# A change to a kernel

A Trainium2 kernel in raw Bass. Each change is traced through the code before it is run; then its result is given, and at the end why.

## The inputs

From the reference program:

~~~python
kernel_name = 'mk_lm_tower_d1_tok_ids1024_r4_fa41df'
~~~

The reference program's inputs, by name, type and shape:

~~~text
x: int32 [16, 256]
L0_tok_emb: float32 [8000, 256]
L0_tok_w_q: float32 [256, 256]
L0_tok_w_k: float32 [256, 256]
L0_tok_w_v: float32 [256, 256]
L0_tok_pos_enc: float32 [512, 256]
L0_attn_ln_w: float32 [256]
L0_attn_ln_b: float32 [256]
L0_attn_in_proj_w: float32 [1288, 256]
L0_attn_conv_w: float32 [768, 4]
L0_attn_conv_b: float32 [768]
L0_attn_dt_bias: float32 [8]
L0_attn_A_log: float32 [8]
L0_attn_D: float32 [8]
L0_attn_norm_w: float32 [512]
L0_attn_out_proj_w: float32 [256, 512]
L0_ffn_w_router: float32 [256, 8]
L0_ffn_w1: float32 [8, 256, 1024]
L0_ffn_w2: float32 [8, 1024, 256]
L0_ffn_bias: float32 [1, 1, 256]
~~~

## The kernel

This version passes the check below. Parts that the changes do not touch are left out, as marked.

~~~python
import concourse.bass as bass
from concourse import mybir
from contextlib import ExitStack
F32 = mybir.dt.float32
F32R = mybir.dt.float32r
BF16 = mybir.dt.bfloat16
I32 = mybir.dt.int32
U32 = mybir.dt.uint32
ALU = mybir.AluOpType
ACT = mybir.ActivationFunctionType
AX = mybir.AxisListType
P = 128
EPS = 1e-5
LOG_TERMS = [2 * c for c in (0.1401222997817208, 0.13999570405708373, 0.20010849539480854, 0.333332065661304)]
class Turn:
    def __init__(self, reg, shift=0):
        self.reg, self.shift = reg, shift
    def value(self, factor, rest):
        return self.reg * factor + (self.shift * factor + rest)
# ... lines 20 to 24 left out
    def now(self, r, p, step=None):
        step = self.steps if step is None else step
        return r.value(2 * self.steps, self.credit - 2 * self.steps + p * self.steps + step)
# ... lines 28 to 35 left out
    def now(self, r, p):
        return r.value(self.per_turn, self.credit)
# ... lines 38 to 40 left out
class Chain:
# ... lines 42 to 44 left out
    def mark(self, ins):
        self.count += 1
        ins.then_inc(self.sem, 1)
        return self.count
    def wait(self, count=None):
# ... lines 50 to 69 left out
def lm_block(nc, tokens, emb, w_qT, w_kT, w_v, pos_encT, ln_w, ln_b, in_wT, conv_w, conv_b, dt_bias, A_log,
# ... lines 71 to 74 left out
    KD = DM // P
    L = 2 * P
    NB = T // L
    PAIRS = NB // 2
    DI = out_wT.shape[0]
# ... lines 80 to 86 left out
    NE = w_router.shape[2]
# ... lines 88 to 94 left out
    ROW = slots_dram.shape[1]
    C_W0, C_E0, C_TOK = DM, DM + 2, DM + 3
    assert (L, KD, MC, NS, TAPS) == (256, 2, 6, 128, 4) and NH * P == 1024 and NE == 8 and HD * NH == 4 * P
    FRONT_LINKS, BACK_LINKS, RESIDUAL_LINKS, ROUTING_LINKS, MOE_LINKS, N_EARLY, N_SMALL = 29, 4, 4, 14, 4, 2, 10
    with ExitStack() as ctx:
# ... lines 100 to 103 left out
        def signal(name, steps=1, credit=0):
            return Signal(sem(name), steps, credit)
# ... lines 106 to 118 left out
        first = ExitStack()
        fb = lambda name, shape, dt=F32: sb(name, shape, dt, first)
# ... lines 121 to 173 left out
        across = pair("across", [P, P])
        skip_diag = fb("skip_diag", [P, KI, P])
        xdec = pair("xdec", [P, DI])
        h2 = pair("h2", [P, KD, DM])
        hb = pair("hb", [P, KD, DM])
        rows = pair("rows", [P, KD, ROW])
        v2T = pair("v2T", [P, KD, L])
        nmax = pair("nmax", [P, KD]); rsum = pair("rsum", [P, KD]); rinv = pair("rinv", [P, KD])
        stats = pair("stats", [P, KD, 6]); mv = pair("mv", [P, KD, 2])
        lnv = pair("lnv", [P, 2, KD]); lnr = pair("lnr", [P, 2, KD]); lnm = pair("lnm", [P, KD])
        hu_s = pair("hu_s", [P, KD]); shift = pair("shift", [P, 2, KD])
# ... lines 185 to 198 left out
        first.close()
# ... lines 200 to 218 left out
        bank = [[ctx.enter_context(nc.psum_tensor(f"bank{p}{i}", [P, 512], F32)) for i in range(4)]
# ... lines 220 to 235 left out
        s_diag = sem("s_diag")
        s_wqk = sem("s_wqk")
        s_template = sem("s_template")
        s_fill = sem("s_fill")
        s_dump = sem("s_dump")
        idx_ready = signal("idx_ready", 1, 2)
        gathered = dma_signal("gathered", 16 * KD, 16 * KD)
        xT_psum = signal("xT_psum"); xT_ready = signal("xT_ready")
        tT_psum = signal("tT_psum"); v_psum = signal("v_psum"); tT_ready = signal("tT_ready")
# ... lines 245 to 251 stand in the diff
        dty_ready = signal("dty_ready"); dtn_ready = signal("dtn_ready"); dtw_ready = signal("dtw_ready"); a_ready = signal("a_ready")
        seg_in = signal("seg_in", 2)
        z_psum = signal("z_psum", 2); sz_ready = signal("sz_ready", 2)
        btg_psum = signal("btg_psum"); bs_ready = signal("bs_ready"); gm_ready = signal("gm_ready")
        xs_psum = signal("xs_psum", 2); xs_ready = signal("xs_ready", 2); xdt_ready = signal("xdt_ready", 2)
        seg_psum = signal("seg_psum", 4); decay_ready = signal("decay_ready", 4)
        edec_ready = signal("edec_ready"); xdec_ready = signal("xdec_ready")
        m_ready = [signal(f"m{c}_ready") for c in range(KD)]; skip_ready = signal("skip_ready", 2)
        yd_psum = signal("yd_psum", 2); yo_psum = signal("yo_psum")
        y_ready = signal("y_ready", 2); ss_ready = signal("ss_ready")
        yT_psum = signal("yT_psum", 2); yT_ready = signal("yT_ready", 2)
        msq_ready = signal("msq_ready"); rms_ready = signal("rms_ready")
        out_psum = signal("out_psum"); h2_ready = signal("h2_ready", 1, 2)
        lv2_ready = signal("lv2_ready"); lr2_ready = signal("lr2_ready")
        nm2_ready = signal("nm2_ready"); v2_ready = signal("v2_ready"); hb_ready = signal("hb_ready")
        hb_stored = dma_signal("hb_stored", 16, 16)
        v2T_psum = signal("v2T_psum"); v2T_ready = signal("v2T_ready")
        logit_psum = signal("logit_psum"); lg_ready = signal("lg_ready"); le_ready = signal("le_ready")
        ohs_ready = signal("ohs_ready"); pos_psum = signal("pos_psum"); pos_taken = signal("pos_taken"); slot_ready = signal("slot_ready", 1, 2)
        scattered = dma_signal("scattered", 64)
        rows_free = signal("rows_free", 1, 2)
        row_info = signal("row_info"); tok_next = signal("tok_next", 1, 2)
# ... lines 274 to 298 left out
        H_BANKS, Y0, CHUNKS = 4, 2 * JS, KF
        CHUNK = 2 * KD * FF // CHUNKS
        def run_experts(loop, turn):
            with loop(1, NE // 2) as r:
                turn(r, False)
            turn(NE // 2, True)
        def bc(ap, shape):
            return ap.to_broadcast(shape)
        GROUPS = (2, 0, 1)
        XBC_BANK, Z_BANK, SEG_BANK = (2, 0, 3), (2, 0), (1, 3, 0, 2)
# ... lines 309 to 316 stand in the diff
        y_bank = bank[1][2:4]
        block = ctx.enter_context(nc.Block(no_gpsimd_drain=True))
        @block.sync
        def _(sp):
            sp.dma_start(tok_all[:, 0:N_TILES], tokens).then_inc(s_tok, 16)
            sp.dma_start(wqk_in[:, 0, :, :], w_qT.rearrange("(k p) n -> p k n", p=P)).then_inc(s_qk, 16)
            sp.dma_start(wqk_in[:, 1, :, :], w_kT.rearrange("(k p) n -> p k n", p=P)).then_inc(s_qk, 16)
            sp.dma_start(posT[:, :, :], pos_encT).then_inc(s_early, 16)
            sp.dma_start(wv[:, :, :], w_v.rearrange("(k p) n -> p k n", p=P)).then_inc(s_early, 16)
            sp.wait_ge(gathered[0], gathered.per_turn)
# ... lines 327 to 329 left out
            small = [
                (lnw[:, :], ln_w), (lnb[:, :], ln_b), (alog[:, :], bc(A_log, [P, NH])), (nw[:, :], norm_w),
                (dtb[:, :], bc(dt_bias, [P, NH])), (cw[:, :, :], conv_w), (cb[:, :], conv_b),
                (dskip[:, :], bc(D_skip, [P, NH])), (wr[:, :, :], w_router), (bias_b[:, :], bc(bias, [P, DM])),
            ]
            assert len(small) == N_SMALL
            for dst, src in small:
                sp.dma_start(dst, src).then_inc(s_small, 16)
# ... lines 338 to 341 left out
            sp.dma_start(slots_dram.rearrange("(n p) c -> p n c", p=P),
                         zero_row[:, :].unsqueeze(1).to_broadcast([P, NSLOT // P, ROW])).then_inc(s_fill, 16)
            sp.dma_start(out[T:T + CAP, :].rearrange("(j p) n -> p j n", p=P),
                         zero_row[:, 0:DM].unsqueeze(1).to_broadcast([P, JS, DM])).then_inc(s_dump, 16)
# ... lines 346 to 392 left out
        def _(pool):
# ... lines 394 to 445 left out
            def scale_w_out():
                pool.wait_ge(s_wout, 16)
                pool.wait_ge(s_small, 16 * N_SMALL)
                g.tensor_tensor(w_out[:, :, :], w_out[:, :, :], bc(nw[:, :].unsqueeze(2), [P, KI, DM]), ALU.mult)\
                    .then_inc(w_out_ready, 1)
            def gather_next(r, p):
                hold(pool, xT_psum[p], xT_psum.now(r, p))
                hold(pool, gathered[p], gathered.before(r, p))
                take_tokens(p, r.value(2 * KD, KD * p))
                hold(pool, idx_ready[p], idx_ready.now(r, p))
                gather(p)
            def norm_roots(r, p):
                pool.wait_ge(lnv_ready[p], lnv_ready.now(r, p))
                g.tensor_tensor(lnr[p][:, :, :].rearrange("p a c -> p (a c)"),
# ... lines 460 to 466 stand in the diff
                for part, a_part in ((seg_hi, a_hi), (seg_lo, a_lo)):
                    ins = g.tensor_tensor(part[p][:, c, :, :], bc(tri[:, :].unsqueeze(1), [P, NH, P]),
                                          bc(a_part[p][:, c, :].unsqueeze(2).bitcast(F32), [P, NH, P]), ALU.mult)
                ins.then_inc(seg_in[p], 1)
            def decayed_x(r, p):
                pool.wait_ge(edec_ready[p], edec_ready.now(r, p))
                pool.wait_ge(xdt_ready[p], xdt_ready.now(r, p, 1))
                g.tensor_tensor(xdec[p][:, :].rearrange("p (h d) -> p h d", h=NH),
                                xdt[p][:, 0, :].rearrange("p (h d) -> p h d", h=NH),
                                bc(edec[p][:, :].unsqueeze(2), [P, NH, HD]), ALU.mult).then_inc(xdec_ready[p], 1)
            def skip_x(r, p, c):
                pool.wait_ge(xs_ready[p], xs_ready.now(r, p, c + 1))
                g.tensor_tensor(xs[p][:, c, :].rearrange("p (h d) -> p h d", h=NH),
                                xs[p][:, c, :].rearrange("p (h d) -> p h d", h=NH),
                                bc(dskip[:, :].unsqueeze(2), [P, NH, HD]), ALU.mult).then_inc(skip_ready[p], 1)
            def skip_matrices():
                g.tensor_tensor(skip_diag[:, :, :].rearrange("p m (j d) -> p m j d", j=2),
                                bc(ident[:, :].rearrange("p (j d) -> p j d", j=2).unsqueeze(1), [P, KI, 2, HD]),
                                bc(dskip[:, :].rearrange("p (m j) -> p m j", j=2).unsqueeze(3), [P, KI, 2, HD]),
# ... lines 486 to 494 left out
            def with_bias(r, p):
                pool.wait_ge(hb_stored[p], hb_stored.before(r, p))
                pool.wait_ge(h2_ready[p], h2_ready.now(r, p))
                g.tensor_tensor(hb[p][:, :, :], h2[p][:, :, :], bc(bias_b[:, :].unsqueeze(1), [P, KD, DM]),
                                ALU.add).then_inc(hb_ready[p], 1)
            def describe_rows(t, p):
                hold(pool, tok_next[p], tok_next.now(t, p, 0))
                hold(pool, ohs_ready[p], ohs_ready.now(t, p))
                g.tensor_copy(rows[p][:, :, C_TOK].bitcast(I32), tok_iota[:, :])
                g.tensor_copy(rows[p][:, :, C_E0], topf[p][:, :, 0])
                g.tensor_tensor(rows[p][:, :, C_W0:C_W0 + 2], top[p][:, :, 0:2],
                                bc(linv[p][:, :].unsqueeze(2), [P, KD, 2]), ALU.mult).then_inc(row_info[p], 1)
                g.tensor_tensor(tok_iota[:, :], tok_iota[:, :], tok_step[:, :], ALU.add).then_inc(tok_next[p], 1)
            def scatter_rows(t, p):
# ... lines 509 to 511 left out
                for c in range(KD):
                    for k in range(2):
                        g.indirect_dma_start(
                            slots_dram, bass.IndirectOffsetOnAxis(ap=slot[p][:, 2 * c + k:2 * c + k + 1], axis=0),
                            rows[p][:, c, :], None, bounds_check=NSLOT - 1, oob_is_err=False)\
# ... lines 517 to 520 left out
            def half(p, f, b, t, nf, final=False):
                q = 1 - p
                if not f:
                    if b:
                        second_root(t, p)
                        pool.wait_ge(y_ready[q], y_ready.now(b, q, 1))
                        with_bias(Turn(b.reg, b.shift - 1), q)
# ... lines 528 to 597 left out
            def experts(r, last):
                add_results(r * 2 - 1, 0)
                if last:
# ... lines 601 to 607 left out
        def _(act):
# ... lines 609 to 612 left out
            def copy(dst, src, signal_, func=ACT.Copy, **kw):
                sc.activation(dst, src, func, **kw).then_inc(signal_, 1)
            def flat(t):
                return t.rearrange("p a b -> p (a b)")
            def query_side(r, p):
                act.wait_ge(tT_psum[p], tT_psum.now(r, p))
                copy(flat(tT[p][:, :, :]), bank[p][1][:, :], tT_ready[p])
            def score_exps(r, p):
                act.wait_ge(nmax_ready[p], nmax_ready.now(r, p))
                for c in range(KD):
                    ins = sc.activation(probs[p][:, c, :], bank[p][3][:, c * L:(c + 1) * L], ACT.Exp,
# ... lines 624 to 630 stand in the diff
                ins.then_inc(hn_ready[p], 1)
            def norm_2(t, p):
                act.wait_ge(nm2_ready[p], nm2_ready.now(t, p))
                act.wait_ge(rows_free[p], rows_free.before(t, p))
                for c in range(KD):
                    ins = sc.activation(rows[p][:, c, 0:DM], h2[p][:, c, :], ACT.Identity,
# ... lines 637 to 642 stand in the diff
                ins.then_inc(hu_ready[p], 1)
            def mixer_input(r, p):
                act.wait_ge(hnT_psum[p], hnT_psum.now(r, p))
                for dst in (hT_hi, hT):
                    for k in range(KD):
                        ins = sc.activation(dst[p][:, k, :], bank[p][1][:, k * L:(k + 1) * L], ACT.Identity,
                                            scale=lnw[:, k:k + 1], bias=lnb[:, k:k + 1])
                ins.then_inc(hT_ready[p], 1)
            def dt_exp(r, p):
# ... lines 652 to 671 left out
            def state_copy(r, p):
                act.wait_ge(btg_psum[p], btg_psum.now(r, p))
                sc.activation(across[p][:, :], bank[1 - p][3][:, 0:P], ACT.Copy)
# ... lines 675 to 678 left out
            def state_inputs(r, p):
                act.wait_ge(btg_psum[p], btg_psum.now(r, p))
                sc.activation(across[p][:, :], bank[p][3][:, 0:P], ACT.Copy)
# ... lines 682 to 690 left out
            def decayed_x(r, p):
                act.wait_ge(edec_ready[p], edec_ready.now(r, p))
                act.wait_ge(xdt_ready[p], xdt_ready.now(r, p, 1))
                for h in range(NH):
                    at = slice(h * HD, (h + 1) * HD)
                    ins = sc.activation(xdec[p][:, at], xdt[p][:, 0, at], ACT.Copy, scale=edec[p][:, h:h + 1])
# ... lines 697 to 712 left out
            def transposed_rows(t, p):
                act.wait_ge(v2T_psum[p], v2T_psum.now(t, p))
                copy(flat(v2T[p][:, :, :]), bank[p][2][:, :], v2T_ready[p])
# ... lines 716 to 802 left out
            def experts(r, last):
                for g in range(2 * NG):
                    for m in range(KF):
# ... lines 806 to 812 left out
                        if g % NG == NG - 1 and not (last and g // NG):
                            high_weights(r * 2 + g // NG, 1 - g // NG, m)
                    if last and g == 2 * NG - 2:
# ... lines 816 to 826 left out
        def _(dve):
# ... lines 828 to 830 left out
            def heads(t):
                return t.rearrange("p (h d) -> p h d", h=NH)
            prep = Chain(dve, s_prep, 0)
            dve.wait_ge(s_tok, 16)
            prep.mark(vc.tensor_scalar(tok_neg[:, :], tok_all[:, 0:N_TILES], 0.0, float(VOCAB), ALU.is_lt, ALU.mult))
            prep.wait()
            prep.mark(vc.tensor_tensor(tok_neg[:, :], tok_neg[:, :], tok_all[:, 0:N_TILES], ALU.add))
# ... lines 838 to 850 left out
            def half(p, f, b, t, nf, final=False):
                front = Chain(dve, front_chain, FRONT_LINKS, f, p)
                back = Chain(dve, back_chain, BACK_LINKS, b, 1 - p)
                routing = Chain(dve, routing_chain, ROUTING_LINKS, t, p)
                def norm_stats(ch, p, src, st6, mean_var):
                    for c in range(KD):
                        last = ch.mark(vc.bn_stats(st6[:, c, :], src[:, c, :]))
                    hold(dve, ch.sem, ch.value(last))
                    for c in range(KD):
                        last = ch.mark(vc.bn_aggr(mean_var[:, c, :], st6[:, c, :]))
# ... lines 861 to 865 left out
                def scale_v(r, p):
                    dve.wait_ge(probs_ready[p], probs_ready.now(r, p))
                    front.mark(vc.reciprocal(rinv[p][:, :], rsum[p][:, :]))
                    front.wait()
                    dve.wait_ge(v_psum[p], v_psum.now(r, p))
                    vc.tensor_tensor(v[p][:, :, :], bank[p][2][:, :].rearrange("p (c d) -> p c d", c=KD),
                                     bc(rinv[p][:, :].unsqueeze(2), [P, KD, DM]), ALU.mult).then_inc(v_ready[p], 1)
                def norm_1(r, p):
                    dve.wait_ge(o_psum[p], o_psum.now(r, p))
                    norm_stats(front, p, bank[p][0][:, :].rearrange("p (c d) -> p c d", c=KD), stats[p], mv[p])
                    vc.tensor_scalar(lnm[p][:, :], mv[p][:, :, 0], -1.0, None, ALU.mult)
# ... lines 877 to 883 left out
                def dt_in(r, p):
                    dve.wait_ge(dt_psum[p], dt_psum.now(r, p))
                    vc.tensor_tensor(dty[p][:, :, :], bank[p][1][:, 0:KD * NH].rearrange("p (c h) -> p c h", c=KD),
                                     bc(dtb[:, :].unsqueeze(1), [P, KD, NH]), ALU.add).then_inc(dty_ready[p], 1)
                def softplus(r, p, n):
# ... lines 889 to 893 left out
                    elif n <= terms + 8:
                        front.wait(softplus.last)
# ... lines 896 to 912 left out
                    elif n == terms + 6:
                        ins = vc.tensor_tensor(a_[p][:, :, :], dt_[p][:, :, :], bc(neg_a[:, :].unsqueeze(1), [P, KD, NH]),
# ... lines 915 to 920 left out
                    if n < terms + 8:
                        softplus.last = front.mark(ins)
                def conv(r, p, i):
# ... lines 924 to 926 left out
                    for back in range(1, TAPS):
                        for h in range(2):
# ... lines 929 to 931 left out
                            ins = vc.scalar_tensor_tensor(
                                out=xc[p][:, m, back:], in0=bank[p][XBC_BANK[i]][:, h * L:(h + 1) * L - back],
                                scalar=cw[:, m, TAPS - 1 - back:TAPS - back], in1=xc[p][:, m, back:],
                                op0=ALU.mult, op1=ALU.add)
                            if back < TAPS - 1:
                                done[h] = front.mark(ins)
                            elif h == 1:
                                ins.then_inc(conv_done[p], 1)
                            if i < 2:
                                softplus(r, p, 2 * (TAPS - 1) * i + 2 * (back - 1) + h)
                    if i == 1:
                        softplus(r, p, 4 * (TAPS - 1))
                def segment_inputs(r, p, part, a_part):
                    dve.wait_ge(a_ready[p], a_ready.now(r, p))
                    dve.wait_ge(seg_in[p], seg_in.now(r, p, 1))
                    ins = vc.tensor_tensor(part[p][:, 1, :, :], bc(tri[:, :].unsqueeze(1), [P, NH, P]),
                                           bc(a_part[p][:, 1, :].unsqueeze(2).bitcast(F32), [P, NH, P]), ALU.mult)
                    if part is seg_lo:
                        ins.then_inc(seg_in[p], 1)
                def mask_scores(r, p, where):
                    dve.wait_ge(bs_ready[p], bs_ready.now(r, p))
                    vc.tensor_tensor(gm[p][:, :, :], bank[where][3][:, P:3 * P].rearrange("p (c l) -> p c l", c=KD),
                                     bc(tri[:, :].unsqueeze(1), [P, KD, P]), ALU.mult).then_inc(gm_ready[p], 1)
                def times_dt_early(r, p, c):
                    dve.wait_ge(xs_psum[p], xs_psum.now(r, p, c + 1))
                    vc.tensor_tensor(heads(xdt[p][:, c, :]), heads(bank[(p, 1 - p)[c]][2][:, :]),
                                     bc(dt_[p][:, c, :].unsqueeze(2), [P, NH, HD]), ALU.mult).then_inc(xdt_ready[p], 1)
                def times_dt(r, p, c):
                    dve.wait_ge(xs_ready[p], xs_ready.now(r, p, c + 1))
                    vc.tensor_tensor(heads(xdt[p][:, c, :]), heads(bank[p][XS_BANK[c]][:, :]),
                                     bc(dt_[p][:, c, :].unsqueeze(2), [P, NH, HD]), ALU.mult).then_inc(xdt_ready[p], 1)
                def decay_scores(r, p, c):
                    dve.wait_ge(decay_ready[p], decay_ready.now(r, p, 2 * c + 2))
                    dve.wait_ge(edec_ready[p], edec_ready.now(r, p))
                    dve.wait_ge(gm_ready[p], gm_ready.now(r, p))
                    vc.tensor_tensor(seg[p][:, c, :, :], seg[p][:, c, :, :], bc(gm[p][:, c, :].unsqueeze(1), [P, NH, P]),
                                     ALU.mult).then_inc(m_ready[c][p], 1)
                def gated(r, p, c, last):
                    dve.wait_ge(sz_ready[p], sz_ready.now(r, p, c + 1))
                    back.wait(last)
                    vc.tensor_tensor(y[p][:, c, :], y[p][:, c, :], sz[p][:, c, :], ALU.mult).then_inc(y_ready[p], 1)
                def first_y(r, p):
                    dve.wait_ge(yd_psum[p], yd_psum.now(r, p, 1))
                    dve.wait_ge(skip_ready[p], skip_ready.now(r, p, 1))
                    own = back.mark(vc.tensor_tensor(y[p][:, 0, :], bank[p][YD_BANK[0]][:, :], xs[p][:, 0, :], ALU.add))
                    gated(r, p, 0, own)
                def carried_y(r, p):
                    dve.wait_ge(yo_psum[p], yo_psum.now(r, p))
                    carried_y.last = back.mark(vc.tensor_tensor(heads(y[p][:, 1, :]), heads(bank[p][3][:, :]),
                                                                bc(ea[p][:, :].unsqueeze(2), [P, NH, HD]), ALU.mult))
                def second_y(r, p):
                    back.wait(carried_y.last)
                    dve.wait_ge(skip_ready[p], skip_ready.now(r, p, 2))
                    back.mark(vc.tensor_tensor(y[p][:, 1, :], y[p][:, 1, :], xs[p][:, 1, :], ALU.add))
                    back.wait()
                    dve.wait_ge(yd_psum[p], yd_psum.now(r, p))
                    own = back.mark(vc.tensor_tensor(y[p][:, 1, :], bank[p][YD_BANK[1]][:, :], y[p][:, 1, :], ALU.add))
                    gated(r, p, 1, own)
                def last_y(r, p):
                    dve.wait_ge(yd_psum[p], yd_psum.now(r, p, 1))
# ... lines 992 to 997 stand in the diff
                    gated(r, p, 1, own)
                def mean_square(r, p):
                    dve.wait_ge(ss_ready[p], ss_ready.now(r, p))
                    vc.tensor_scalar(msq[p][:, :], ss[p][:, :], 1.0 / DI, EPS, ALU.mult, ALU.add)\
                        .then_inc(msq_ready[p], 1)
                def residual_sum(r, p, where):
                    dve.wait_ge(out_psum[p], out_psum.now(r, p))
                    dve.wait_ge(rms_ready[p], rms_ready.now(r, p))
                    dve.wait_ge(hu_ready[p], hu_ready.now(r, p))
                    for c in range(KD):
                        ins = vc.scalar_tensor_tensor(out=h2[p][:, c, :], in0=bank[where][0][:, c * DM:(c + 1) * DM],
                                                      scalar=rms[p][:, c:c + 1], in1=hu[p][:, c, :],
                                                      op0=ALU.mult, op1=ALU.add)
                    ins.then_inc(h2_ready[p], 1)
                def residual_norm(r, p):
                    own = Chain(dve, residual_chain, RESIDUAL_LINKS, r, p)
                    hold(dve, h2_ready[p], h2_ready.now(r, p))
                    norm_stats(own, p, h2[p], stats2[p], mv2[p])
                    vc.tensor_scalar(lm2[p][:, :], mv2[p][:, :, 0], -1.0, None, ALU.mult)
                    vc.tensor_scalar(lv2[p][:, :], mv2[p][:, :, 1], EPS, None, ALU.add).then_inc(lv2_ready[p], 1)
                    own.close()
                def residual(r, p, where):
                    residual_sum(r, p, where)
                    residual_norm(r, p)
                def router_in(t, p):
                    dve.wait_ge(logit_psum[p], logit_psum.now(t, p))
                    logits = bank[p][3][:, 0:KD * NE].rearrange("p (c e) -> p c e", c=KD)
                    routing.mark(vc.tensor_reduce(lmax[p][:, :], logits, AX.X, ALU.max, negate=True))
                    routing.wait()
                    vc.tensor_tensor(lg[p][:, :, :], logits, bc(lmax[p][:, :].unsqueeze(2), [P, KD, NE]), ALU.add)\
                        .then_inc(lg_ready[p], 1)
                def router_top(t, p):
                    dve.wait_ge(le_ready[p], le_ready.now(t, p))
                    summed = routing.mark(vc.tensor_reduce(lsum[p][:, :], le[p][:, :, :], AX.X, ALU.add))
                    for c in range(KD):
                        last = routing.mark(vc.max(top[p][:, c, :], le[p][:, c, :]))
                    routing.wait(summed)
                    routing.mark(vc.reciprocal(linv[p][:, :], lsum[p][:, :]))
                    hold(dve, routing.sem, routing.value(last))
                    for c in range(KD):
                        routing.mark(vc.max_index(topi[p][:, c, :], top[p][:, c, :], le[p][:, c, :]))
                    routing.wait()
                    routing.mark(vc.tensor_copy(topf[p][:, :, :], topi[p][:, :, 0:2]))
                    routing.wait()
                    routing.mark(vc.tensor_tensor(oh[p][:, :, :, :].rearrange("p c k e -> p (c k) e"),
                                             bc(e_iota[:, :].unsqueeze(1), [P, 2 * KD, NE]),
                                             bc(flat(topf[p][:, :, :]).unsqueeze(2), [P, 2 * KD, NE]), ALU.is_equal))
# ... lines 1045 to 1047 left out
                def slots_of(t, p):
                    dve.wait_ge(pos_psum[p], pos_psum.now(t, p))
                    dve.wait_ge(slot_ready[p], slot_ready.before(t, p))
                    vc.tensor_tensor(ohp[p][:, :, :, :], oh[p][:, :, :, :],
                                     bc(bank[p][3][:, CHOICES:CHOICES + KD * NE].rearrange("p (c e) -> p c e", c=KD)
                                        .unsqueeze(2), [P, KD, 2, NE]), ALU.mult).then_inc(pos_taken[p], 1)
                    dve.wait_ge(pos_taken[p], pos_taken.now(t, p))
                    summed = routing.mark(vc.tensor_reduce(
# ... lines 1056 to 1059 left out
                    kept = routing.mark(vc.tensor_scalar(valid[p][:, :], offs[p][:, :], float(CAP), None, ALU.is_lt))
                    routing.wait(kept)
                    placed = routing.mark(vc.scalar_tensor_tensor(out=sl[p][:, :], in0=sl[p][:, :],
# ... lines 1063 to 1066 left out
                def describe_rows(t, p):
                    dve.wait_ge(tok_next[1 - p], tok_next.now(t, 1 - p))
                    dve.wait_ge(ohs_ready[p], ohs_ready.now(t, p))
                    vc.tensor_copy(rows[p][:, :, C_TOK].bitcast(I32), tok_iota[:, :])
                    vc.tensor_copy(rows[p][:, :, C_E0], topf[p][:, :, 0])
                    vc.tensor_tensor(rows[p][:, :, C_W0:C_W0 + 2], top[p][:, :, 0:2],
                                     bc(linv[p][:, :].unsqueeze(2), [P, KD, 2]), ALU.mult).then_inc(row_info[p], 1)
                def with_bias(r, p):
                    dve.wait_ge(hb_stored[p], hb_stored.before(r, p))
                    vc.tensor_tensor(hb[p][:, :, :], h2[p][:, :, :], bc(bias_b[:, :].unsqueeze(1), [P, KD, DM]),
                                     ALU.add).then_inc(hb_ready[p], 1)
                def count_choices(p):
                    for c in range(KD):
                        routing.mark(vc.tensor_tensor(oh_sum[:, :], oh_sum[:, :], ohs[p][:, c, :], ALU.add))
                        routing.wait()
                q = 1 - p
                if b and not f:
                    residual(t, p, p)
                    mask_scores(b, q, p)
                    segment_inputs(b, q, seg_hi, a_hi)
                    times_dt_early(b, q, 0)
                    segment_inputs(b, q, seg_lo, a_lo)
# ... lines 1089 to 1099 stand in the diff
                    routing.close()
                    return
                if f:
                    query_max(f, p)
                if b:
                    mask_scores(b, q, q)
                if f:
                    scale_v(f, p)
                if b:
                    times_dt(b, q, 0)
# ... lines 1110 to 1112 left out
                if f and not b:
                    dve.wait_ge(s_small, 16 * N_SMALL)
                    dve.wait_ge(s_nega, 1)
                    prep.mark(vc.tensor_scalar(neg_a[:, :], neg_a[:, :], -1.0, None, ALU.mult))
                    prep.wait()
                if t:
                    router_in(t, p)
                if b:
                    times_dt(b, q, 1)
                if b:
                    decay_scores(b, q, 1)
                if t:
                    router_top(t, p)
                if b:
                    carried_y(b, q)
                    first_y(b, q)
                if f:
                    split_hT(f, p)
                if b:
                    second_y(b, q)
                if f:
                    dt_in(f, p)
                if not f:
                    describe_rows(t, p)
                if t:
                    slots_of(t, p)
                if not f:
                    with_bias(t, p)
# ... lines 1141 to 1152 left out
                if b and nf:
                    residual(b, q, q)
                if f:
                    front.close()
                if b:
                    back.close()
# ... lines 1159 to 1165 left out
            prep.mark(vc.memset(e_now[:, :], 0.0))
# ... lines 1167 to 1176 left out
            def experts(r, last):
                def slot_infos(e, q):
# ... lines 1179 to 1183 left out
                    ch.mark(vc.tensor_scalar(is_first[q][:, :], xe[q][:, :, C_E0], e_now[:, :], None, ALU.is_equal))
                    ch.wait()
                    ch.mark(vc.tensor_tensor(wd[q][:, :], wd[q][:, :], is_first[q][:, :], ALU.mult))
# ... lines 1187 to 1189 left out
                    ch.mark(vc.scalar_tensor_tensor(out=unfilled[q][:, :], in0=xe[q][:, :, C_TOK].bitcast(I32),
                                                    scalar=float(T), in1=spare_row[:, :], op0=ALU.is_ge, op1=ALU.mult))
                    ch.wait()
                    ch.mark(vc.tensor_tensor(tok_slot[q][:, :], xe[q][:, :, C_TOK].bitcast(I32), unfilled[q][:, :],
# ... lines 1194 to 1212 left out
                def weigh(g):
                    q, half = g // NG, g % NG
                    for n in range(2 if last and g == 2 * NG - 2 else 4):
                        if half == NG - 1 and n >= 2 and not (last and q):
                            low_weights(r * 2 + q, 1 - q, n - 2, (w1_split, w2_split)[n - 2])
                        j = 4 * half + n
                        if last and g == 2 * NG - 1 and n == 0:
                            dve.wait_ge(fetched[1], 16 * (JS // 2))
                        dve.wait_ge(y_psum, r * (2 * JS) + (Y0 + 4 * g + n + 1 - 2 * JS))
                        if last and g == 2 * NG - 1:
# ... lines 1223 to 1229 left out
                if last is None:
# ... lines 1231 to 1241 left out
                for g in range(2 * NG):
                    split_h(g)
                    if not (last and g + 1 == 2 * NG):
                        split_x(g + 1)
                    weigh(g)
                    if last and g == 2 * NG - 2:
# ... lines 1248 to 1253 left out
                    if g + 1 == 2 * NG and not last:
# ... lines 1255 to 1258 left out
        def _(pe):
            te = nc.tensor
            def keep_clock(spare, times):
                for _ in range(times):
                    te.matmul(bank[spare][1][:, 0:P], ident[:, :], ident[:, :], start=True, stop=True)
            pe.wait_ge(s_masks, 1)
            keep_clock(1, 7)
            pe.wait_ge(s_qk, 32)
            for m in range(KD):
                for k in range(KD):
                    ins = te.matmul(bank[0][0][:, m * DM:(m + 1) * DM], wqk_in[:, 0, k, m * P:(m + 1) * P],
                                    wqk_in[:, 1, k, :], start=(k == 0), stop=(k == KD - 1))
            ins.then_inc(s_wqk, 1)
            def transposes(p, b, srcs):
                for n, src in enumerate(srcs):
                    ins = te.transpose(bank[p][b][:, n * P:(n + 1) * P], src, ident[:, :])
# ... lines 1275 to 1279 left out
            def half(p, f, b, t, nf, final=False):
                def query_side(r, p):
                    pe.wait_ge(xT_ready[p], xT_ready.now(r, p))
                    for m in range(KD):
                        for k in range(KD):
                            ins = te.matmul(bank[p][1][:, m * L:(m + 1) * L], wqk[:, k, m * P:(m + 1) * P],
                                            xT[p][:, k, :], start=(k == 0), stop=(k == KD - 1))
                    ins.then_inc(tT_psum[p], 1)
                def values(r, p):
                    for c in range(KD):
                        for k in range(KD):
                            ins = te.matmul(bank[p][2][:, c * DM:(c + 1) * DM], xT[p][:, k, c * P:(c + 1) * P],
                                            wv[:, k, :], start=(k == 0), stop=(k == KD - 1))
                    ins.then_inc(v_psum[p], 1)
                def scores(r, p):
                    pe.wait_ge(tT_ready[p], tT_ready.now(r, p))
                    for c in range(KD):
                        for k in range(KD):
                            ins = te.matmul(bank[p][3][:, c * L:(c + 1) * L], xT[p][:, k, c * P:(c + 1) * P],
                                            tT[p][:, k, :], start=(k == 0), stop=(k == KD - 1))
                    ins.then_inc(st_psum[p], 1)
                def attend(r, p):
                    pe.wait_ge(v_ready[p], v_ready.now(r, p))
                    pe.wait_ge(h2_ready[p], h2_ready.before(r, p))
                    for c in range(KD):
                        for k in range(KD):
                            ins = te.matmul(bank[p][0][:, c * DM:(c + 1) * DM], probs[p][:, k, c * P:(c + 1) * P],
                                            v[p][:, k, :], start=(k == 0), stop=(k == KD - 1))
                    ins.then_inc(o_psum[p], 1)
                def to_hT(r, p):
                    pe.wait_ge(hn_ready[p], hn_ready.now(r, p))
                    transposes(p, 1, [hn[p][:, c, k * P:(k + 1) * P] for k in range(KD) for c in range(KD)])\
                        .then_inc(hnT_psum[p], 1)
                def project(p, dst, transposed, k, tokens_, columns, first_, last_):
# ... lines 1314 to 1316 left out
                    for n, (h_, w_) in enumerate(pairs_):
                        ins = te.matmul(dst, *((w_, h_) if transposed else (h_, w_)), start=first_ and n == 0,
                                        stop=last_ and n == 2)
                    return ins
                def project_dt(r, p):
                    pe.wait_ge(w_in_split, 2 * KD)
                    pe.wait_ge(hT_ready[p], hT_ready.now(r, p))
                    for c in range(KD):
                        for k in range(KD):
                            ins = te.matmul(bank[p][1][:, c * NH:(c + 1) * NH], hT[p][:, k, c * P:(c + 1) * P],
                                            w_dt[:, k, :], start=(k == 0), stop=(k == KD - 1))
                    ins.then_inc(dt_psum[p], 1)
                def project_channels(r, p, i):
# ... lines 1330 to 1333 left out
                    if i == 1:
                        pe.wait_ge(hu_ready[p], hu_ready.now(r, p))
# ... lines 1336 to 1349 left out
                def state_inputs(r, p, where):
# ... lines 1351 to 1354 left out
                    te.matmul(bank[where][3][:, 0:P], xc[p][:, KI, 0:P], xc[p][:, KI + 1, P:2 * P], start=True, stop=True)
                    for c in range(KD):
                        te.matmul(bank[where][3][:, (c + 1) * P:(c + 2) * P], xc[p][:, KI, c * P:(c + 1) * P],
                                  xc[p][:, KI + 1, c * P:(c + 1) * P], start=True, stop=True)
                    te.matmul(bank[where][3][:, 3 * P:3 * P + NH], tri[:, :], a_[p][:, 1, :], start=True, stop=True)\
                        .then_inc(btg_psum[p], 1)
                def segment_sums(r, p, i):
# ... lines 1362 to 1373 left out
                    for part in (seg_hi, seg_lo):
                        ins = te.matmul(bank[p][SEG_BANK[i]][:, :], below_r[:, :],
                                        part[p][:, c, 4 * half:4 * half + 4, :].rearrange("p h l -> p (h l)"),
                                        start=part is seg_hi, stop=part is seg_lo)
                    ins.then_inc(seg_psum[p], 1)
                def x_to_rows(r, p, c, where=None):
                    if c == 0:
                        pe.wait_ge(sz_ready[p], sz_ready.now(r, p, 1))
                        pe.wait_ge(xc_ready[p], xc_ready.now(r, p))
                    elif where is None:
                        pe.wait_ge(decay_ready[p], decay_ready.now(r, p, 1))
                    transposes(p if where is None else where, XS_BANK[c] if where is None else 2, [xc[p][:, m, c * P:(c + 1) * P] for m in range(KI)])\
                        .then_inc(xs_psum[p], 1)
                def across_chunks(r, p):
                    pe.wait_ge(decay_ready[p], decay_ready.now(r, p, 2))
                    pe.wait_ge(bs_ready[p], bs_ready.now(r, p))
                    pe.wait_ge(xdec_ready[p], xdec_ready.now(r, p))
                    te.matmul(bank[p][3][:, :], across[p][:, :], xdec[p][:, :], start=True, stop=True)\
                        .then_inc(yo_psum[p], 1)
                def own_chunk(r, p, c):
                    pe.wait_ge(m_ready[c][p], m_ready[c].now(r, p))
                    if c == 0:
                        pe.wait_ge(xs_ready[p], xs_ready.now(r, p, 2))
                        pe.wait_ge(xdt_ready[p], xdt_ready.now(r, p, 2))
                    for h in range(NH):
                        ins = te.matmul(bank[p][YD_BANK[c]][:, h * HD:(h + 1) * HD], seg[p][:, c, h, :],
                                        xdt[p][:, c, h * HD:(h + 1) * HD], start=True, stop=True)
                    ins.then_inc(yd_psum[p], 1)
                def skips(r, p, c):
                    if c == 0:
                        pe.wait_ge(decay_ready[p], decay_ready.now(r, p, 1))
# ... lines 1405 to 1408 left out
                    for m in range(KI):
                        te.matmul((bank[p][YD_BANK[0]], bank[1 - p][3])[c][:, m * P:(m + 1) * P], xc[p][:, m, c * P:(c + 1) * P],
                                  skip_diag[:, m, :], start=(m == 0), stop=False)
                def own_on_skips(r, p, c):
                    pe.wait_ge(m_ready[c][p], m_ready[c].now(r, p))
                    pe.wait_ge(xdt_ready[p], xdt_ready.now(r, p, c + 1))
                    for h in range(NH):
                        ins = te.matmul((bank[p][YD_BANK[0]], bank[1 - p][3])[c][:, h * HD:(h + 1) * HD], seg[p][:, c, h, :],
                                        xdt[p][:, c, h * HD:(h + 1) * HD], start=False, stop=(h == NH - 1))
                    ins.then_inc(yd_psum[p], 1)
# ... lines 1419 to 1422 left out
                def project_rows(r, p, c, where, ks=range(KI)):
                    pe.wait_ge(w_out_ready, 1)
                    pe.wait_ge(yT_ready[p], yT_ready.now(r, p, c + 1))
                    for k in ks:
                        ins = te.matmul(bank[where][0][:, c * DM:(c + 1) * DM], yT[p][:, c, k, :], w_out[:, k, :],
# ... lines 1428 to 1434 left out
                def to_v2T(t, p):
# ... lines 1436 to 1438 left out
                    transposes(p, 2, [rows[p][:, c, k * P:(k + 1) * P] for k in range(KD) for c in range(KD)])\
                        .then_inc(v2T_psum[p], 1)
                def route(t, p):
                    pe.wait_ge(v2T_ready[p], v2T_ready.now(t, p))
                    for c in range(KD):
                        for k in range(KD):
                            ins = te.matmul(bank[p][3][:, c * NE:(c + 1) * NE], v2T[p][:, k, c * P:(c + 1) * P],
                                            wr[:, k, :], start=(k == 0), stop=(k == KD - 1))
                    ins.then_inc(logit_psum[p], 1)
                def choices_before(t, p):
                    pe.wait_ge(ohs_ready[p], ohs_ready.now(t, p))
                    for c in range(KD):
                        dst = bank[p][3][:, CHOICES + c * NE:CHOICES + (c + 1) * NE]
                        te.matmul(dst, before_b[:, :], ohs[p][:, c, :], start=True, stop=False)
                        for cc in range(c):
                            te.matmul(dst, ones_b[:, :], ohs[p][:, cc, :], start=False, stop=False)
                        ins = te.matmul(dst, ones_b[:, :], oh_sum[:, :], start=False, stop=True)
                    ins.then_inc(pos_psum[p], 1)
                q = 1 - p
                if b and not f:
                    project_z(b, q, 0)
                    project_z(b, q, 1)
                    state_inputs(b, q, p)
                    keep_clock(p, DRAIN["rows"])
                    x_to_rows(b, q, 0)
                    segment_sums(b, q, 0)
                    x_to_rows(b, q, 1, p)
# ... lines 1466 to 1477 stand in the diff
                    pe.wait_ge(h2_ready[p], h2_ready.now(t, p))
                    project_rows(b, q, 0, p, range(KI // 2))
                    to_yT(b, q, 1)
                    project_rows(b, q, 0, p, range(KI // 2, KI))
                    project_rows(b, q, 1, p)
# ... lines 1483 to 1491 stand in the diff
                    choices_before(t, p)
                    return
                if not b:
                    keep_clock(q, FILL["t"])
                if f:
                    query_side(f, p)
                if b:
                    project_z(b, q, 0)
                    project_z(b, q, 1)
                if not b:
                    keep_clock(q, FILL["scores"])
# ... lines 1503 to 1512 left out
                if not b:
                    keep_clock(q, FILL["attend"])
                if f:
                    attend(f, p)
                if t:
                    to_v2T(t, p)
                if b:
                    x_to_rows(b, q, 1)
                    segment_sums(b, q, 2)
                if t:
                    route(t, p)
                if b:
                    segment_sums(b, q, 3)
                    across_chunks(b, q)
                    own_chunk(b, q, 0)
                if not b:
                    keep_clock(q, FILL["hT"])
                if f:
                    to_hT(f, p)
                if b:
                    own_chunk(b, q, 1)
                if t:
                    choices_before(t, p)
                if not b:
                    keep_clock(q, FILL["dt"])
                if f:
                    project_dt(f, p)
# ... lines 1540 to 1556 left out
            keep_clock(1, 2)
# ... lines 1558 to 1560 left out
            run_batches(te.Fori, half, PAIRS)
            keep_clock(0, 38)
            pe.wait_ge(part_done, 1)
            pe.sem_inc(y_psum, Y0)
            def three(out_, hi, lo, rhi, rlo, first_, last_):
                te.matmul(out_, hi, rhi, start=first_, stop=False)
                te.matmul(out_, hi, rlo, start=False, stop=False)
                return te.matmul(out_, lo, rhi, start=False, stop=last_)
            def experts(r, last):
                def turn_x(g):
# ... lines 1571 to 1574 left out
                    for k in range(KD):
                        for j in range(4):
                            ins = te.transpose(x_bank[k][:, j * P:(j + 1) * P],
# ... lines 1578 to 1604 left out
                if last is None:
                    pe.wait_ge(xe_split, 1)
                    pe.wait_ge(first_rows, 16)
                    for k, signal_ in ((0, first_half), (1, xeT_psum)):
                        for j in range(4):
                            if k == 0 and j == 2:
                                pe.wait_ge(xe_loaded[0][0], 16)
                            ins = te.transpose(x_bank[k][:, j * P:(j + 1) * P], xe[0][:, j, k * P:(k + 1) * P],
                                               ident[:, :])
                        ins.then_inc(signal_, 1)
                    keep_clock(0, 3)
                    return
                for g in range(2 * NG):
                    first_product(g)
                    if not (last and g + 1 == 2 * NG):
# ... lines 1620 to 1622 left out
            run_experts(te.Fori, experts)
# ... lines 1624 to 1663 left out
~~~

## The check

Each version is built for the chip and then run in the instruction-level simulator with its race detector on. The run must end, and the outputs must be finite and agree with the reference within bounds. A version can fail by a data race, a semaphore race, a deadlock, NaN or inf, wrong values, a read of memory that it has not written, or a refusal by the build. The simulator fills memory that was never written with NaN and refuses most reads of bytes that still belong to an earlier tile. The race detector takes semaphore waits and drains, with what follows from them, as order. Queue order serves between TensorE's matmuls and transposes, except in the row-tile case below; on another engine it does not order a compute instruction's write after an earlier compute instruction's read, whatever the distance. It also counts as data races, when nothing orders them, two engines on one PSUM bank and 32-partition quadrant, reads included; two matmuls from different row tiles of one tiling mode into one bank and quadrant; and two Pool instructions in which different Q7 cores both read or both write the same 16 partitions, the cores being counted from each operand's start partition. A wait on an engine's compute instruction covers its earlier compute instructions. Most reads of SBUF or PSUM bytes last written under another tensor's name are refused, padding included.

## Change 1, to the kernel above

~~~diff
--- before.py
+++ after.py
@@ -245,7 +245,7 @@
         st_psum = signal("st_psum"); nmax_ready = signal("nmax_ready"); probs_ready = signal("probs_ready")
         v_ready = signal("v_ready"); o_psum = signal("o_psum")
         lnv_ready = signal("lnv_ready"); lnr_ready = signal("lnr_ready")
-        hn_ready = signal("hn_ready"); hu_coef = signal("hu_coef"); hu_ready = signal("hu_ready")
+        hn_ready = signal("hn_ready"); hn_coef = signal("hn_coef"); hu_coef = signal("hu_coef"); hu_ready = signal("hu_ready")
         hnT_psum = signal("hnT_psum"); hT_ready = signal("hT_ready"); hT_split = signal("hT_split")
         dt_psum = signal("dt_psum"); xbc_psum = signal("xbc_psum", 3); tap_ready = signal("tap_ready", 3)
         conv_done = signal("conv_done", 3); xc_ready = signal("xc_ready", 3)
@@ -309,8 +309,8 @@
         CHOICES = KD * NE
         XS_BANK, YD_BANK, YT_BANK = (2, 1), (1, 0), (3, 1)
         FILL = dict(t=4, scores=4, attend=5, hT=18, dt=8)
-        DRAIN = dict(rows=2, seg2=3, state=1)
-        LAST = dict(v2T=10, route=2, choices=9)
+        DRAIN = dict(rows=2)
+        LAST = dict(first=9, v2T=2, route=2, choices=9)
         PER_TURN = 2 * NG * KF
         h_bank = bank[0]
         x_bank = bank[1][0:2]
@@ -460,7 +460,8 @@
                                 lnv[p][:, :, :].rearrange("p a c -> p (a c)"),
                                 neg_half[:, :], ALU.pow).then_inc(lnr_ready[p], 1)
                 hold(pool, lnr_ready[p], lnr_ready.now(r, p))
-                g.tensor_tensor(shift[p][:, :, :], lnr[p][:, :, :], bc(lnm[p][:, :].unsqueeze(1), [P, 2, KD]), ALU.mult)
+                g.tensor_tensor(shift[p][:, :, :], lnr[p][:, :, :], bc(lnm[p][:, :].unsqueeze(1), [P, 2, KD]), ALU.mult)\
+                    .then_inc(hn_coef[p], 1)
                 g.tensor_scalar(hu_s[p][:, :], lnr[p][:, 0, :], 1.0, 1.0, ALU.mult, ALU.add).then_inc(hu_coef[p], 1)
             def segment_inputs(r, p, c):
                 pool.wait_ge(a_ready[p], a_ready.now(r, p))
@@ -624,7 +625,7 @@
                                         bias=nmax[p][:, c:c + 1], accum_out=rsum[p][:, c:c + 1])
                 ins.then_inc(probs_ready[p], 1)
             def normed(r, p):
-                act.wait_ge(hu_coef[p], hu_coef.now(r, p))
+                act.wait_ge(hn_coef[p], hn_coef.now(r, p))
                 for c in range(KD):
                     ins = sc.activation(hn[p][:, c, :], bank[p][0][:, c * DM:(c + 1) * DM], ACT.Identity,
                                         scale=lnr[p][:, 1, c:c + 1], bias=shift[p][:, 1, c:c + 1])
@@ -637,6 +638,7 @@
                                         scale=lr2[p][:, c:c + 1], bias=nm2[p][:, c:c + 1])
                 ins.then_inc(v2_ready[p], 1)
             def residuals(r, p):
+                act.wait_ge(hu_coef[p], hu_coef.now(r, p))
                 for c in range(KD):
                     ins = sc.activation(hu[p][:, c, :], bank[p][0][:, c * DM:(c + 1) * DM], ACT.Identity,
                                         scale=hu_s[p][:, c:c + 1], bias=shift[p][:, 0, c:c + 1])
@@ -992,6 +994,7 @@
                     dve.wait_ge(sz_ready[p], sz_ready.now(r, p))
                     vc.tensor_tensor(y[p][:, 0, :], bank[p][YD_BANK[0]][:, :], sz[p][:, 0, :], ALU.mult)\
                         .then_inc(y_ready[p], 1)
+                    carried_y(r, p)
                     back.wait(carried_y.last)
                     dve.wait_ge(yd_psum[p], yd_psum.now(r, p))
                     own = back.mark(vc.tensor_tensor(y[p][:, 1, :], bank[1 - p][3][:, :], y[p][:, 1, :], ALU.add))
@@ -1089,11 +1092,11 @@
                     decay_scores(b, q, 0)
                     times_dt_early(b, q, 1)
                     decay_scores(b, q, 1)
-                    carried_y(b, q)
                     last_y(b, q)
                     mean_square(b, q)
-                    residual(b, q, p)
+                    residual_sum(b, q, p)
                     router_in(t, p)
+                    residual_norm(b, q)
                     router_top(t, p)
                     slots_of(t, p)
                     count_choices(p)
@@ -1466,12 +1469,10 @@
                     segment_sums(b, q, 1)
                     skips(b, q, 1)
                     skips(b, q, 0)
-                    keep_clock(p, DRAIN["seg2"])
                     segment_sums(b, q, 2)
                     segment_sums(b, q, 3)
-                    keep_clock(p, DRAIN["state"])
+                    own_on_skips(b, q, 0)
                     across_chunks(b, q)
-                    own_on_skips(b, q, 0)
                     own_on_skips(b, q, 1)
                     to_yT(b, q, 0)
                     to_v2T(t, p)
@@ -1483,9 +1484,10 @@
                     route(t, p)
                     return
                 if not f:
+                    keep_clock(p, LAST["first"])
+                    choices_before(t, q)
                     keep_clock(p, LAST["v2T"])
                     to_v2T(t, p)
-                    choices_before(t, q)
                     keep_clock(p, LAST["route"])
                     route(t, p)
                     keep_clock(p, LAST["choices"])
~~~

### Trace

1. Hunks in order.
- Signals: adds `hn_coef`, indexed by `[p]`.
- Constants: `DRAIN` loses `seg2` and `state`; `LAST` gains `first=9`, and `v2T` goes from 10 to 2.
- Pool `norm_roots`: the `shift` product now increments `hn_coef[p]`.
- ACT `normed`: waits on `hn_coef` instead of `hu_coef`.
- ACT `residuals`: waits on `hu_coef` before reading `hu_s`, `shift` and `bank[p][0]`.
- DVE `last_y`: `carried_y(r, p)` is called inside it, after the first `y_ready` increment. It reads `bank[p][3]` and `ea`, and writes `y[p][:, 1, :]`.
- DVE drain half: the earlier `carried_y(b, q)` goes, and `residual` is split around `router_in(t, p)`.
- PE drain half: two `keep_clock` calls go, and `own_on_skips(b, q, 0)` moves ahead of `across_chunks`.
- PE last half: `choices_before(t, q)` moves ahead of `to_v2T(t, p)`, with 9 clock matmuls in front.

2. Does `normed` still see finished coefficients? It reads `lnr[p][:, 1, ...]` and `shift[p][:, 1, ...]`. The Pool queue issues `pow` (incrementing `lnr_ready`), holds on it, then issues the `shift` product, which increments `hn_coef`. A wait on that product covers both writes. `hn_coef` has one step per turn and no credit, like `hu_coef`, so its first value is 1 and the `now` value grows by 1 per turn. Closed by `.then_inc(hn_coef[p], 1)`.

3. Does `residuals` see `hu_s`? It now has its own `act.wait_ge(hu_coef[p], hu_coef.now(r, p))`, and `hu_s` is the instruction that increments it. Could the next turn's `pow` overwrite `lnr` while the `hu_s` instruction still reads it? That read precedes `hu_coef`, then `residuals`, then `hu_ready`. PE waits for `hu_ready` in `project_channels` at `i == 1`, and the residual sum waits for it too, ahead of the next front work of the same parity. The order that used to pass through `normed` now passes through `residuals`. The added semaphores are one parity pair. The total against the 256 of the Trainium skill's overview cannot be formed from the printed lines, though growth is small.

4. PE drain half, counts for batch b at parity q. Could the moved `own_on_skips(b, q, 0)` block? It waits for `m_ready[0]` and `xdt_ready` step 1. DVE supplies these in `decay_scores(b, q, 0)` and `times_dt_early(b, q, 0)`, both before `last_y`. `decay_scores(0)` needs decay step 2, from segment sums 0 and 1, which PE issues earlier. No cycle. Accumulation: `skips(b, q, 0)` opens `bank[q][1]` with `start` at m = 0, and the own matmuls follow with `start=False`. Between them come sums 2 and 3 into `bank[q][0]` and `bank[q][2]` (`SEG_BANK` = (1, 3, 0, 2)). No other start lands in `bank[q][1]`; the removed `keep_clock(p, ...)` calls wrote `bank[p][1]`, the other parity. `skips(b, q, 1)` sits in `bank[1 - q][3]` = `bank[p][3]`, and `across_chunks` starts a group in `bank[q][3]`, a different bank. Sound.

5. `bank[q][3]` after the DVE move. Writer: `across_chunks` issues `te.matmul(bank[p][3][:, :], across..., xdec...)` and increments `yo_psum`. Reader: `carried_y` waits for `yo_psum` and reads `heads(bank[p][3][:, :])`. With the parity argument q, both are `bank[q][3]`. The next PE writer of that bank is `to_yT(b, q, 0)`, since `YT_BANK = (3, 1)` gives bank 3 for c = 0. What holds that transpose back until the DVE read is over?

6. Before the change DVE ran `carried_y`, then `last_y`: product of `bank[q][1]` by `sz` into `y[q][:, 0, :]`, `y_ready` step 1. The transpose of `y[q][:, 0, :]` needs `y_ready` step 1, and an increment on a later DVE instruction covers the earlier `carried_y`, so the bank was free. The steady half has the same sequence: `carried_y(b, q)` before `first_y(b, q)`.

7. After the change DVE runs: wait `yd_psum` step 1, wait `sz_ready`, product into `y[q][:, 0, :]` with `.then_inc(y_ready[p], 1)`, and only then `carried_y` with its read of `bank[q][3]`. `y_ready` step 1 no longer covers that read. PE runs own 0, `across_chunks`, own 1, `to_yT(b, q, 0)`. Can a wait on own 1 order it? It asks for `m_ready[1]` and `xdt_ready` step 2, both signalled before `last_y` begins. `yo_psum` orders PE's write before DVE's read, but nothing in the other direction. The chain link marked by `carried_y` is waited on by DVE only; `y_ready` step 2 comes after it, and that is the condition for c = 1.

8. The body of `to_yT` lies in left-out lines 1419 to 1422. The step convention and `YT_BANK` fix its likely wait at `y_ready.now(r, p, c + 1)` and its bank at 3. Those four lines are unchanged by the diff and needed no more than `y_ready` in the passing code. Only an unseen, redundant wait could close this. Overlap is also real in time: DVE can be streaming 512 columns out of `bank[q][3]` once `across_chunks` ends, while PE finishes eight short matmuls and moves on to the transposes. The Trainium skill's PSUM page says that a TensorE write against a VectorE read of one bank and quadrant collides. The detector needs only the missing order.

9. Split residual: `residual_sum(b, q, p)` waits for `out_psum`, `router_in(t, p)` for `logit_psum`. PE issues the row projections before `route(t, p)`, which depends on `v2T`, not on `residual_norm(b, q)`. `residual_norm` uses its own chain, so the routing values stay in sequence. No block.

10. Last half: `choices_before(t, q)` needs `ohs_ready` from the drain half's `router_top(t, p)`, which needs only the earlier `route`. `slots_of` then receives `pos_psum`. `to_v2T` follows and needs `residual_norm`, already issued ahead of `router_top`. No cycle. The clock matmuls write column block 0 to P of `bank[p][1]`, here the former `bank[q][1]`; its last ACT read, of the c = 1 transposes, was waited for through `yT_ready` before the second row projection.

11. Weighing: the coefficient split, PE reordering and last-half move stand up. The displaced `carried_y` leaves DVE's read of `bank[q][3]` unordered with PE's `to_yT(b, q, 0)` write on every schedule. The forecast is a data race at that bank in the drain half, with the unseen body of `to_yT` as the only reservation.

Verdict before the run: it fails with a data race (chance of passing: 8 in 100).

### Result

The version failed with a data race.

~~~text
PsumBankConflict: PSUM bank conflict (core 0): PE WRITE(bank13) and the earlier DVE READ(bank13) both use PSUM bank 7, partitions 0-31, and nothing orders them: the earlier instruction is DVE instruction #1284 and engine PE is only synchronized with DVE instructions through #1283.
Prior Instruction I-3034 : DVE TensorTensor wait:S[yo_psum]>=16 out=[dt.float32@y1_set+512:[[1024, 128], [1, 512]]] in=[dt.float32@bank13_set:[[512, 128], [1, 512]], dt.float32@ea1_set:[[8, 128], [1, 8], [0, 64]]] op=AluOpType.mult  update:S[back_chain]++1
Current Instruction I-4829 :  PE Matmult wait:S[y_ready]>=31 out=[dt.float32@bank13_set:[[512, 128], [1, 128]]] in=[dt.float32@ident_set:[[128, 128], [1, 128]], dt.float32@y1_set:[[1024, 128], [1, 128]]] start_tensor_calc=True stop_tensor_calc=True is_transpose=True tile_size=(128, 128) tile_position=(0, 0) 
~~~

## Trying a fix

Steps 5 to 8 found this fault. DVE #1284, I-3034, is `carried_y` reading `bank13`; PE I-4829 is the c = 0 transpose, waiting only for `y_ready` >= 31, hence DVE #1283. The repair puts the read before the product that signals.

~~~diff
--- before.py
+++ after.py
@@ -993,7 +993,7 @@
                     dve.wait_ge(yd_psum[p], yd_psum.now(r, p, 1))
                     dve.wait_ge(sz_ready[p], sz_ready.now(r, p))
+                    carried_y(r, p)
                     vc.tensor_tensor(y[p][:, 0, :], bank[p][YD_BANK[0]][:, :], sz[p][:, 0, :], ALU.mult)\
                         .then_inc(y_ready[p], 1)
-                    carried_y(r, p)
                     back.wait(carried_y.last)
                     dve.wait_ge(yd_psum[p], yd_psum.now(r, p))
~~~

The first `y_ready` increment now sits on an instruction after `carried_y`, so the transpose's existing wait covers the read of `bank[q][3]`. Chain counts stay the same. `yo_psum` needs `across_chunks`, which PE issues before `to_yT` and which needs nothing from this product, so no cycle arises. The remaining risk is a second fault in the split residual or the last half, where the ACT and Pool order is left out; it is judged small. Chance of passing: 88 in 100.

The patched version passed the check.

The run confirms that with `carried_y` ahead of the product, `y_ready` step 1 covers the read of `bank[q][3]`; the patched version was not run on a chip. The patch cures the fault. It gives up one part of the change: the chunk 0 product no longer goes before the wait for `yo_psum`, so it cannot overlap `across_chunks`. The change's other hunks passed together; none was tested alone.

## Why change 1 failed

The rule comes from the stated check: PE and DVE on one bank and quadrant need an order. Before the change `carried_y` preceded the product that increments `y_ready`, so the transpose's wait covered its read. A chip could be harmed when the accesses overlap: the Trainium skill's PSUM page says that this raises `PSUM_COLLISION` and that colliding reads mostly get wrong data. The failing version was not run on a chip.

The trace in hindsight. Step 7 decided it, and it holds. Two side statements are false. Step 2: "the `now` value grows by 1 per turn"; the formula `r.value(2 * self.steps, ...)` raises it by 2 per r at one parity, from 1 at parity 0 and 2 at parity 1. Step 3: "The added semaphores are one parity pair"; `Signal(sem(name), steps, credit)` makes one semaphore for both parities, and `S[yo_psum]>=16` fits 2·8 − 2 + 1 + 1. Neither touches the finding. Step 8 rested on the left-out body of `to_yT`; the message settles that doubt, showing `y_ready` as the printed wait and `bank13_set` as the output. The patched version passed, so no second fault stood behind the first under this check.

To carry over. When a PSUM access moves past the instruction whose increment another engine waits on, check whether that engine's next access to the same bank and quadrant is still ordered after the moved one, by that wait or by another chain of waits or drains; a wait on a compute instruction covers only the incrementing instruction, the earlier compute instructions of its engine, and what those were ordered after.
